# Rebalancing of the MoE loop: head/rest splits moved to GpSimd, SiLU results kept in the PSUM hidden banks, divided-expert table and semaphore waits reworked

A Trainium2 kernel in raw Bass, reviewed for correctness before it was run.

## The reference

~~~python
import numpy as np
import jax
import jax.numpy as jnp
def _softmax(x, axis=-1):
    return jax.nn.softmax(x, axis=axis)
def _gelu(x):
    return jax.nn.gelu(x, approximate=True)
def _silu(x):
    return jax.nn.silu(x)
def _sigmoid(x):
    return jax.nn.sigmoid(x)
def _layernorm(x, axis=-1, eps=1e-05):
    m = jnp.mean(x, axis=axis, keepdims=True)
    v = jnp.var(x, axis=axis, keepdims=True)
    return (x - m) / jnp.sqrt(v + eps)
def _scatter_add(tgt, idx, src, axis=0):
    return tgt.at[idx].add(src)
def _segment_sum(src, seg, n):
    return jax.ops.segment_sum(src, seg, n)
kernel_name = 'mk_xattn_ffn_d1_seqx_r8_e49411'
def setup_inputs(seed: int=0):
    np.random.seed(seed)
    _w = jnp.asarray
    def _rec_inputs():
        import jax
        import jax.numpy as jnp
        _rk = jax.random.key(seed)
        x = -0.000125 + 0.9999 * jax.random.normal(jax.random.fold_in(_rk, 1), (8, 256, 128), jnp.float32)
        _lenS = 256 - jax.random.randint(jax.random.fold_in(_rk, 7), (8,), 0, max(1, 256 // 4) + 1, jnp.int32)
        _lenS2 = 256 - jax.random.randint(jax.random.fold_in(_rk, 8), (8,), 0, max(1, 256 // 4) + 1, jnp.int32)
        _ctx_768P = jax.random.normal(jax.random.fold_in(_rk, 11), (8, 16, 96), jnp.float32)
        _ctx_768c = jax.random.dirichlet(jax.random.fold_in(_rk, 511), 0.3 * jnp.ones((16,), jnp.float32), (8, 256))
        _ctx_768t = jnp.einsum('bsk,bkd->bsd', _ctx_768c, _ctx_768P)
        _ctx_768t = _ctx_768t * jax.lax.rsqrt(jnp.mean(jnp.square(_ctx_768t)) + 1e-12) * 0.953939
        ctx_768 = -5.15168e-05 + 0.999825 * (_ctx_768t + 0.3 * jax.random.normal(jax.random.fold_in(_rk, 611), (8, 256, 96), jnp.float32))
        return (x, ctx_768)
    x, ctx_768 = _rec_inputs()
    def _L0_xattn_setup():
        import jax, jax.numpy as jnp
        import numpy as np
        EPS = 1e-05
        key = jax.random.key(seed)
        ks = jax.random.split(key, 6)
        B, Nq, Nk, Dq, Dk = (16, 256, 256, 128, 96)
        s = lambda d: 1.0 / np.sqrt(d)
        return {'q': jax.random.normal(ks[0], (B, Nq, Dq), dtype=jnp.float32), 'k': jax.random.normal(ks[1], (B, Nk, Dk), dtype=jnp.float32), 'Wq': jax.random.normal(ks[2], (Dq, Dq), dtype=jnp.float32) * s(Dq), 'Wk': jax.random.normal(ks[3], (Dq, Dk), dtype=jnp.float32) * s(Dk), 'Wv': jax.random.normal(ks[4], (Dq, Dk), dtype=jnp.float32) * s(Dk), 'Wo': jax.random.normal(ks[5], (Dq, Dq), dtype=jnp.float32) * s(Dq)}
    _L0_xattn_all = _L0_xattn_setup()
    _L0_xattn_in = {k: v for k, v in _L0_xattn_all.items() if k in ('Wq', 'Wk', 'Wv', 'Wo')}
    del _L0_xattn_all
    def _L0_ffn_setup():
        import jax, jax.numpy as jnp
        import numpy as np
        D_MODEL = 128
        FFN = 128
        N_EXPERTS = 8
        N_SHARED = 1
        TOP_K = 2
        B, S = (2, 256)
        def _swiglu(h):
            a, b = jnp.split(h, 2, axis=-1)
            return jax.nn.silu(a) * b
        key = jax.random.key(seed)
        ks = jax.random.split(key, 12)
        sc = 0.02
        return {'x': jax.random.normal(ks[0], (B, S, D_MODEL), dtype=jnp.float32), 'gate_w': jax.random.normal(ks[1], (D_MODEL, N_EXPERTS), dtype=jnp.float32) * sc, 'gate_b': jnp.zeros((N_EXPERTS,), dtype=jnp.float32), 'sw1': jax.random.normal(ks[2], (N_SHARED, D_MODEL, 2 * FFN), dtype=jnp.float32) * sc, 'sb1': jnp.zeros((N_SHARED, 2 * FFN), dtype=jnp.float32), 'sw2': jax.random.normal(ks[3], (N_SHARED, FFN, D_MODEL), dtype=jnp.float32) * sc, 'sb2': jnp.zeros((N_SHARED, D_MODEL), dtype=jnp.float32), 'rw1': jax.random.normal(ks[4], (N_EXPERTS, D_MODEL, 2 * FFN), dtype=jnp.float32) * sc, 'rb1': jnp.zeros((N_EXPERTS, 2 * FFN), dtype=jnp.float32), 'rw2': jax.random.normal(ks[5], (N_EXPERTS, FFN, D_MODEL), dtype=jnp.float32) * sc, 'rb2': jnp.zeros((N_EXPERTS, D_MODEL), dtype=jnp.float32)}
    _L0_ffn_all = _L0_ffn_setup()
    _L0_ffn_in = {k: v for k, v in _L0_ffn_all.items() if k in ('gate_w', 'gate_b', 'sw1', 'sb1', 'sw2', 'sb2', 'rw1', 'rb1', 'rw2', 'rb2')}
    del _L0_ffn_all
    return {'x': x, 'ctx_768': ctx_768, 'L0_xattn_Wq': _L0_xattn_in['Wq'], 'L0_xattn_Wk': _L0_xattn_in['Wk'], 'L0_xattn_Wv': _L0_xattn_in['Wv'], 'L0_xattn_Wo': _L0_xattn_in['Wo'], 'L0_ffn_gate_w': _L0_ffn_in['gate_w'], 'L0_ffn_gate_b': _L0_ffn_in['gate_b'], 'L0_ffn_sw1': _L0_ffn_in['sw1'], 'L0_ffn_sb1': _L0_ffn_in['sb1'], 'L0_ffn_sw2': _L0_ffn_in['sw2'], 'L0_ffn_sb2': _L0_ffn_in['sb2'], 'L0_ffn_rw1': _L0_ffn_in['rw1'], 'L0_ffn_rb1': _L0_ffn_in['rb1'], 'L0_ffn_rw2': _L0_ffn_in['rw2'], 'L0_ffn_rb2': _L0_ffn_in['rb2']}
def reference(x, ctx_768, L0_xattn_Wq, L0_xattn_Wk, L0_xattn_Wv, L0_xattn_Wo, L0_ffn_gate_w, L0_ffn_gate_b, L0_ffn_sw1, L0_ffn_sb1, L0_ffn_sw2, L0_ffn_sb2, L0_ffn_rw1, L0_ffn_rb1, L0_ffn_rw2, L0_ffn_rb2):
    import jax
    import jax.numpy as jnp
    def _L0_xattn_ref(q, k, Wq, Wk, Wv, Wo):
        import jax, jax.numpy as jnp
        import numpy as np
        EPS = 1e-05
        query = q @ Wq.T
        key_p = k @ Wk.T
        value = k @ Wv.T
        sim = jnp.einsum('bqd,bkd->bqk', query, key_p)
        mean = jnp.mean(sim, axis=(1, 2), keepdims=True)
        var = jnp.var(sim, axis=(1, 2), keepdims=True)
        sim = (sim - mean) * jax.lax.rsqrt(var + EPS)
        attn = jax.nn.softmax(sim, axis=-1)
        out = jnp.einsum('bqk,bkd->bqd', attn, value)
        return out @ Wo.T
    def _L0_ffn_ref(x, gate_w, gate_b, sw1, sb1, sw2, sb2, rw1, rb1, rw2, rb2):
        import jax, jax.numpy as jnp
        import numpy as np
        D_MODEL = 128
        FFN = 128
        N_EXPERTS = 8
        N_SHARED = 1
        TOP_K = 2
        B, S = (2, 256)
        def _swiglu(h):
            a, b = jnp.split(h, 2, axis=-1)
            return jax.nn.silu(a) * b
        hs = jnp.einsum('bsd,ndf->nbsf', x, sw1) + sb1[:, None, None, :]
        shared_out = jnp.einsum('nbsf,nfd->bsd', _swiglu(hs), sw2) + sb2.sum(0)
        probs = jax.nn.softmax(x @ gate_w + gate_b, axis=-1)
        topk_probs, topk_idx = jax.lax.top_k(probs, TOP_K)
        cw = jnp.sum(jax.nn.one_hot(topk_idx, N_EXPERTS, dtype=x.dtype) * topk_probs[..., None], axis=2)
        hr = jnp.einsum('bsd,edf->ebsf', x, rw1) + rb1[:, None, None, :]
        out_e = jnp.einsum('ebsf,efd->ebsd', _swiglu(hr), rw2) + rb2[:, None, None, :]
        routed_out = jnp.einsum('ebsd,bse->bsd', out_e, cw)
        return shared_out + routed_out
    x = x + _L0_xattn_ref(_layernorm(x, axis=-1), ctx_768, L0_xattn_Wq, L0_xattn_Wk, L0_xattn_Wv, L0_xattn_Wo)
    x = x + _L0_ffn_ref(_layernorm(x, axis=-1), L0_ffn_gate_w, L0_ffn_gate_b, L0_ffn_sw1, L0_ffn_sb1, L0_ffn_sw2, L0_ffn_sb2, L0_ffn_rw1, L0_ffn_rb1, L0_ffn_rw2, L0_ffn_rb2)
    return x
_drawn_inputs = setup_inputs
def setup_inputs(seed=0):
    import zlib
    import numpy as np
    out = dict(_drawn_inputs(seed))
    spreads = {'L0_ffn_gate_b': (0.0, 0.561),
     'L0_ffn_sb1': (0.0, 0.8),
     'L0_ffn_sb2': (0.0, 0.381),
     'L0_ffn_rb1': (0.0, 0.8),
     'L0_ffn_rb2': (0.0, 0.365)}
    factors = {'L0_ffn_gate_w': 3.262,
     'L0_ffn_sw1': 8.0,
     'L0_ffn_sw2': 8.0,
     'L0_ffn_rw1': 8.0,
     'L0_ffn_rw2': 8.0}
    for name, (base, spread) in spreads.items():
        noise = np.random.default_rng([zlib.crc32(name.encode()), seed]).standard_normal(out[name].shape)
        drawn = base * np.exp(spread * noise) if base else spread * noise
        out[name] = jnp.asarray(drawn.astype(out[name].dtype))
    for name, factor in factors.items():
        out[name] = (out[name] * factor).astype(out[name].dtype)
    return out
~~~

## The kernel before

This version passed the check below.

Parts that the change does not touch are left out, as marked.

~~~python
from contextlib import ExitStack
import concourse.bass as bass
from concourse import mybir
F32 = mybir.dt.float32
F32R = mybir.dt.float32r
ALU = mybir.AluOpType
ACT = mybir.ActivationFunctionType
X = mybir.AxisListType.X
P = 128
EPS = 1e-5
TINY = 2.0 ** -125
def xattn_moe_kernel(nc, x, ctx, wq, wk, wv, wo, gate_w, gate_b, sw1, sb1, sw2, sb2, rw1, rb1, rw2, rb2, out):
    B, S, D = x.shape
    DC = ctx.shape[2]
    E = rw1.shape[0]
    NX = E + 1
    FF = rw2.shape[1]
    IB = S // P
    CB = 2
    TC = CB * IB
    N = TC * P
    C = B // CB
    HEAD_ROWS, REST_ROWS, ROWS_END = 64, 96, 112
    BY_PRODUCT = 2
    assert D == P and FF == P and N == 512 and NX % 3 == 0
    with ExitStack() as stack:
        def sb(name, shape, dt=F32):
            return stack.enter_context(nc.sbuf_tensor(name, shape, dt))
        def sem(name):
            return stack.enter_context(nc.semaphore(name))
        bank = [stack.enter_context(nc.psum_tensor(f"bank{i}", [P, 512], F32)) for i in range(8)]
# ... lines 32 to 95 left out
        cw_dram = nc.dram_tensor("cw_dram", [C, E, N], F32).ap()
# ... lines 97 to 99 left out
        out_t = sb("out_t", [P, N])
        x_in = [sem(f"x_in{c}") for c in range(C)]
        ctx_in = [sem(f"ctx_in{c}") for c in range(C)]
        qk_in, wo_in, wv_in = sem("qk_in"), sem("wo_in"), sem("wv_in")
        gate_in, sw1_in, rw1_in, w2_in, b2_in = sem("gate_in"), sem("sw1_in"), sem("rw1_in"), sem("w2_in"), sem("b2_in")
        small_in, stored = sem("small_in"), sem("stored")
        ident_ready, consts_ready, pool_order = sem("ident_ready"), sem("consts_ready"), sem("pool_order")
        pick_clear = sem("pick_clear")
        gate_head_sb, gate_rest_sb, b2_head_sb, b2_ready = sem("gate_head_sb"), sem("gate_rest_sb"), sem("b2_head_sb"), sem("b2_ready")
        w1_head_sb, w1_rest_sb = [sem(f"w1_head_sb{g}") for g in range(4)], [sem(f"w1_rest_sb{g}") for g in range(4)]
        w2_head_sb, w2_rest_sb = sem("w2_head_sb"), sem("w2_rest_sb")
        setup_ps, setup_sb = sem("setup_ps"), sem("setup_sb")
        dve_order = sem("dve_order")
        ln_var, ln_r, xn_ready = [sem("ln1_var"), sem("ln2_var")], [sem("ln1_r"), sem("ln2_r")], sem("xn_ready")
        shift_sb = sem("shift_sb")
        xt_ps, xt_sb, ctxt_ps, ctxt_sb = sem("xt_ps"), sem("xt_sb"), sem("ctxt_ps"), sem("ctxt_sb")
        u_ps, u_ready, v_ps, v_ready = sem("u_ps"), sem("u_ready"), sem("v_ps"), sem("v_ready")
        qk_ps, qk_ready = sem("qk_ps"), sem("qk_ready")
        sim_ps, simstat_sb, simavg_ps, simavg_sb = sem("sim_ps"), sem("simstat_sb"), sem("simavg_ps"), sem("simavg_sb")
        simvar_sb, simr_sb, negmax_sb = sem("simvar_sb"), sem("simr_sb"), sem("negmax_sb")
        prob_sb, probt_ps, probt_sb, attn_ps, x1_ready = sem("prob_sb"), sem("probt_ps"), sem("probt_sb"), sem("attn_ps"), sem("x1_ready")
        x2t_ps, x2_head_sb, x2_rest_sb = sem("x2t_ps"), sem("x2_head_sb"), sem("x2_rest_sb")
        lg_ps, lg_sb = sem("lg_ps"), sem("lg_sb")
        mask_sb, pick_ready = sem("mask_sb"), sem("pick_ready")
        gz_sb, gexp_sb, cw_sb, cwt_ps, cwt_sb = sem("gz_sb"), sem("gexp_sb"), sem("cw_sb"), sem("cwt_ps"), sem("cwt_sb")
        cwrow_sb, cw_out, cw_in = sem("cwrow_sb"), sem("cw_out"), [sem(f"cw_in{g}") for g in range(4)]
        a_ps, b_ps, cw_ps, silu_sb, scaled_sb = sem("a_ps"), sem("b_ps"), sem("cw_ps"), sem("silu_sb"), sem("scaled_sb")
        act_sb, raw_act_sb, y_ps = sem("act_sb"), sem("raw_act_sb"), sem("y_ps")
        act_head_sb, act_rest_sb = sem("act_head_sb"), sem("act_rest_sb")
        out_ps, outt_sb, tok_ps, final_sb = sem("out_ps"), sem("outt_sb"), sem("tok_ps"), sem("final_sb")
        x_dram = x.rearrange("b (p i) d -> p b i d", i=IB)
        ctx_dram = ctx.rearrange("b (p i) d -> p b i d", i=IB)
        out_dram = out.rearrange("(c b) (p i) d -> c p b (i d)", i=IB, b=CB)
        def tiles(c):
            return slice(TC * c, TC * (c + 1))
        def per_token(v, shape):
            return v.unsqueeze(2).broadcast_to(shape)
        CW_B, OUT_B, PROB, LATE = bank[3], bank[4], bank[5:7], bank[7]
        TOKENS = LATE
        TILE_BANKS = [LATE, *PROB, OUT_B]
        FOUR_BANKS_FROM, TOKENS_AT = 4, 7
        def hid(n, half):
            if n < FOUR_BANKS_FROM:
                return bank[(2 * n + half) % 3]
            return bank[((3, 0), (2, 1))[half][(n - FOUR_BANKS_FROM) % 2]]
        def early(c):
            return bank[3:5] if c == 1 else PROB
# ... lines 147 to 158 left out
        def batch_cols(js):
            return slice(S * js[0], S * (js[-1] + 1))
        def u_groups(c):
            return [[0], [1]] if c <= 1 else [[0, 1]]
        def u_count(c, j):
            return CB * c + j + 1 if c <= 1 else c + CB + 1
        def u_bank(c, g):
            return bank[2] if c <= 1 and g == 1 else early(c)[1]
        def late(c, g):
            return bank[2] if c == 0 and g == 1 else LATE
        def average(c):
            return bank[0] if c == 1 else LATE
        GROUPS = [(0, 1), (1, 3), (3, 6), (6, NX)]
        CW_GROUPS = [(0, 1), (1, 2), (2, 4), (4, E)]
        def by_product(c, e):
            return c == 0 and 1 <= e <= BY_PRODUCT
        def arrivals(c, g):
            return c + 1 if CW_GROUPS[g][0] >= BY_PRODUCT else c
        def cw_group(e):
            return next(g for g, (lo, hi) in enumerate(CW_GROUPS) if lo <= e - 1 < hi)
        def group_of(e):
            return next(g for g, (lo, hi) in enumerate(GROUPS) if lo <= e < hi)
        def w1_parts(g):
            lo, hi = GROUPS[g]
            return w1_head[:, lo:hi, :], w1_rest[:, lo:hi, :], w1_sb[:, lo:hi, :]
        PE_AT = {'transpose_inputs': [-4, 1], 'project_u': [-4, 2], 'project_v': [-4, 2], 'scores': [-3, 1], 'scores_average': [-1, 4], 'attend': [3, 4], 'transpose_x2': [6, 4], 'router': [7, 4], 'transpose_cw': [10, 4], 'transpose_prob': [1, 4]}
        ACT_AT = {'input_copies': [-4, 1], 'u_copies': [-4, 1], 'v_copies': [-4, 1], 'exponentials': [0, 2], 'normalise': [5, 1], 'prob_copies': [2, 2], 'x2_heads': [7, 0], 'router_exp': [9, 1], 'cw_copy': [10, 1]}
        DVE_AT = {'first_statistics': [-8, 0], 'statistics_0': [-4, 2], 'x2_rests': [7, 0], 'statistics_1': [-2, 0], 'variance': [-1, 1], 'scale': [-1, 2], 'residual': [3, 2], 'second_shift': [4, 2], 'router_logits': [8, 0], 'router_select': [8, 2], 'router_weights': [9, 0]}
        POOL_AT = {'first_rstd': [-9, 1], 'scores_rstd': [-2, 0], 'second_rstd': [4, 0]}
        OPENING = {("exponentials", 1), ("transpose_prob", 1), ("prob_copies", 1), ("router_exp", 0),
                   ("transpose_inputs", 2), ("input_copies", 2), ("project_u", 2), ("u_copies", 2),
                   ("router_weights", 0), ("first_statistics", 2), ("project_v", 2), ("v_copies", 2),
                   ("transpose_cw", 0), ("cw_copy", 0), ("attend", 1)}
        EARLIER = 2
        def slot_of(c, slot):
            if c == 0:
                return slot - NX
            n = (c - 1) * NX + slot - EARLIER
            return max(n, 0) if c >= 2 else n
        def due(table, n, place):
            return [(piece, c) for piece, (slot, where) in table.items() for c in range(C)
                    if where == place and slot_of(c, slot) == n and (piece, c) not in OPENING]
        def parts(n):
            return [(0, slice(0, N))] if n < NX * C - 1 else [(h, slice(h * N // 2, (h + 1) * N // 2)) for h in range(2)]
        def out_parts(c):
            return parts(NX * (c + 1) - 1)
        LAST = NX * C - 1
        STRAIGHT = 2
        UNREAD = 6
        DOWN_BEHIND, CLOSE_FROM = 3, NX * (C - 1) + 1
        DIVIDED_OF = [(4, 5, 8), (0, 1, 2, 7, 8), (0, 7, 8), range(NX - STRAIGHT)]
        DIVIDED = [n for n in range(NX * C) if n % NX in DIVIDED_OF[n // NX]]
        def parts_slot(m):
            return m + 1 if m >= CLOSE_FROM or m % NX in (0, 2) else m + 2
        def parts_place(m):
            if m >= CLOSE_FROM:
                return "between"
            return {7: "first", 2: "last"}.get(m % NX, "between")
        def divided_in(n, places):
            return [m for m in range(n - 2, n) if m in DIVIDED and parts_slot(m) == n and parts_place(m) in places]
        def downs_in(n):
            return [m for m in range(n - DOWN_BEHIND, n - 1) if m >= 0 and m == n - (2 if m >= CLOSE_FROM else DOWN_BEHIND)]
        W2_GROUPS = [(0, 5), (5, NX)]
        def divided(n):
            return DIVIDED.index(n) + 1
        block = stack.enter_context(nc.Block())
        @block.sync
        def _(sp):
            def load_x(c):
# ... lines 228 to 243 left out
            sp.dma_start(gate_b_sb[:, :], gate_b.partition_broadcast(P)).then_inc(small_in, 16)
            sp.dma_start(w2_sb[:, 0, :], sw2[0]).then_inc(w2_in, 16)
            sp.dma_start(w2_sb[:, 1:NX, :], rw2.rearrange("e f d -> f e d")).then_inc(w2_in, 16)
            sp.wait_ge(consts_ready, 1)
            for at in (HEAD_ROWS, HEAD_ROWS + E, REST_ROWS, REST_ROWS + E):
# ... lines 249 to 252 left out
            def spread_weights(c):
# ... lines 254 to 256 left out
                for g, (lo, hi) in enumerate(CW_GROUPS):
                    if arrivals(c, g) == 0:
                        continue
                    if arrivals(c, g) >= 2:
                        if hi == 1:
                            sp.wait_ge(act_sb, NX * (c - 1) + 2)
                        else:
                            sp.wait_ge(scaled_sb, E * (c - 1) + hi - (c - 1))
                    sp.dma_start(cw_all[:, lo:hi, :], cw_dram[c, lo:hi].partition_broadcast(P)).then_inc(cw_in[g], 16)
            spread_weights(0)
            for c in range(C):
# ... lines 268 to 279 left out
        def _(pool):
            order = [0]
            def wait_own(ins):
                order[0] += 1
                ins.then_inc(pool_order, 1)
                pool.wait_ge(pool_order, order[0])
            def first_rstd(c):
                pool.wait_ge(ln_var[0], c + 1)
                if c >= 2:
                    pool.wait_ge(negmax_sb, c - 1)
                pool.tensor_tensor(row_powers[:, c % 2], ln_veps[:, 2 * (c % 2), :].unsqueeze(1).broadcast_to([P, 2, TC]),
                                   powers[:, :, :], ALU.pow).then_inc(ln_r[0], 1)
            def second_rstd(c, g):
                js = groups(c)[g]
                pool.wait_ge(ln_var[1], upto(c, g))
                if c >= 1:
                    pool.wait_ge(xn_ready, done(c - 1))
                t = slice(IB * js[0], IB * (js[-1] + 1))
                pool.tensor_tensor(ln_rstd[:, t], ln_veps[:, 1, t], minus_half[:, t], ALU.pow).then_inc(ln_r[1], 1)
            def scores_rstd(c):
                pool.wait_ge(simvar_sb, c + 1)
                if c >= 1:
                    pool.wait_ge(prob_sb, CB * c)
                pool.tensor_tensor(sim_r[:, :], sim_veps[:, :], minus_half[:, 0:CB], ALU.pow).then_inc(simr_sb, 1)
            def gate_rests():
                pool.wait_ge(gate_head_sb, 1)
                pool.tensor_tensor(gate_parts[:, 1, :], gate_w_sb[:, :], gate_parts[:, 0, :].bitcast(F32), ALU.subtract).then_inc(gate_rest_sb, 1)
            def w1_rests(g):
                head, rest, whole = w1_parts(g)
                pool.wait_ge(w1_head_sb[g], 1)
                pool.tensor_tensor(rest, whole, head.bitcast(F32), ALU.subtract).then_inc(w1_rest_sb[g], 1)
            def b2_rests():
                low = slice(REST_ROWS, REST_ROWS + 2 * E)
                pool.wait_ge(b2_head_sb, 1)
                pool.wait_ge(w1_rest_sb[2], 1)
                pool.tensor_tensor(b2_parts[low, :], b2_rows[low, :], b2_parts[low, :].bitcast(F32), ALU.subtract).then_inc(b2_ready, 1)
                pool.wait_ge(b2_ready, 1)
            wait_own(pool.memset(minus_half[:, :], -0.5))
            wait_own(pool.memset(ident[:, :], 0.0))
            pool.affine_select(out=ident[:, :], in_=ident[:, :], compare_op=ALU.not_equal, fill=1.0, base=0,
                               pattern=[[-1, P]], channel_multiplier=1).then_inc(ident_ready, 1)
# ... lines 321 to 329 left out
            pool.memset(cw_cols[:, :, :], 0.0).then_inc(consts_ready, 1)
            first_rstd(0)
            first_rstd(1)
            scores_rstd(0)
            pool.wait_ge(negmax_sb, 1)
            gate_rests()
            w1_rests(0)
            w1_rests(1)
            second_rstd(0, 0)
            second_rstd(0, 1)
            scores_rstd(1)
            pool.wait_ge(cw_sb, 1)
            w1_rests(2)
            b2_rests()
            pieces = {"first_rstd": first_rstd, "second_rstd": lambda c: second_rstd(c, 0), "scores_rstd": scores_rstd}
            for n in range(NX * C):
                if n == 2:
                    w1_rests(3)
                for piece, c in due(POOL_AT, n, 0):
                    pieces[piece](c)
                for piece, c in due(POOL_AT, n, 1):
                    pieces[piece](c)
        @block.scalar
        def _(scalar):
            copy = scalar.copy
            def x_copy(c):
                scalar.wait_ge(xt_ps, c + 1)
                if c >= 2:
# ... lines 358 to 364 left out
            def u_copy(c):
                for g, js in enumerate(u_groups(c)):
                    scalar.wait_ge(u_ps, u_count(c, js[-1]))
                    if c >= 2:
# ... lines 369 to 373 left out
            def exponential(c, j, i):
                return scalar.activation(prob[:, j, i, :], early(c)[j][:, i * S:(i + 1) * S], ACT.Exp,
                                         bias=neg_max[:, IB * j + i:IB * j + i + 1],
                                         scale=row_scale[:, IB * j + i:IB * j + i + 1],
                                         accum_out=row_sum[:, j, i:i + 1])
# ... lines 379 to 404 left out
            def x2_heads(c, g):
                cols = batch_cols(groups(c)[g])
                scalar.wait_ge(x2t_ps, upto(c, g))
                copy(x2_head[:, c, cols], late(c, g)[:, cols]).then_inc(x2_head_sb, 1)
            def router_exp(c):
                scalar.wait_ge(gz_sb, c + 1)
# ... lines 411 to 428 left out
            def w2_heads(g):
                lo, hi = W2_GROUPS[g]
                scalar.wait_ge(w2_in, 32)
                copy(w2_head[:, lo:hi, :], w2_sb[:, lo:hi, :]).then_inc(w2_head_sb, 1)
            def act_heads(n):
                scalar.wait_ge(act_sb, n + 1)
                scalar.wait_ge(y_ps, n - 2)
                copy(act_head[:, n % 3, :], act[:, n % 4, :]).then_inc(act_head_sb, 1)
            def expert_silu(c, e):
                n, k = NX * c + e, e % 3
                scalar.wait_ge(a_ps, n + 1)
                if n >= 3:
                    scalar.wait_ge(act_sb, n - 2)
                for _, cols in parts(n):
                    scalar.activation(silu[:, k, cols], hid(n, 0)[:, cols], ACT.Silu, bias=b1_cols[:, 0, e:e + 1]).then_inc(silu_sb, 1)
            def out_bias(c):
                scalar.wait_ge(y_ps, NX * (c + 1) - (STRAIGHT if c == C - 1 else 0))
                if c >= 1:
                    scalar.wait_ge(tok_ps, c)
                for _, cols in out_parts(c):
                    scalar.activation(out_t[:, cols], OUT_B[:, cols], ACT.Identity, bias=sb2_col[:, :]).then_inc(outt_sb, 1)
            for dst, src in ((wk_sb, wk), (wq_sb, wq)):
                scalar.dma_start(dst[:, :], src).then_inc(qk_in, 16)
            scalar.dma_start(wo_sb[:, :], wo).then_inc(wo_in, 16)
# ... lines 453 to 477 left out
            scalar.wait_ge(simavg_ps, 2)
            copy(b1_cols[:, :, :].rearrange("p h e -> p (h e)"), bank[0][:, N - 2 * NX:N]).then_inc(setup_sb, 1)
            ctx_copy(2)
            first_chunk_normalise(range(0, IB))
# ... lines 482 to 501 left out
            pieces = {"input_copies": input_copies, "u_copies": u_copy, "v_copies": v_copy, "exponentials": exponentials,
                      "prob_copies": prob_copies, "x2_heads": lambda c: x2_heads(c, 0),
                      "normalise": lambda c: normalise(c, 0), "router_exp": router_exp, "cw_copy": cw_copy}
            for n in range(NX * C):
                c, e = n // NX, n % NX
                if e == DOWN_BEHIND and c >= 1:
                    out_bias(c - 1)
                for piece, k in due(ACT_AT, n, 0):
                    pieces[piece](k)
                for m in divided_in(n, ("first",)):
                    act_heads(m)
                if n >= 2:
                    expert_silu(c, e)
                for m in divided_in(n, ("between",)):
                    act_heads(m)
                if n == 2:
                    w1_heads(3)
                for piece, k in due(ACT_AT, n, 1):
                    pieces[piece](k)
                for piece, k in due(ACT_AT, n, 2):
                    pieces[piece](k)
                for m in divided_in(n, ("last",)):
                    act_heads(m)
                if n == 2:
                    w2_heads(0)
                    w2_heads(1)
            out_bias(C - 1)
        @block.vector
        def _(dve):
            order = [0]
            def own(ins):
                order[0] += 1
# ... lines 534 to 536 left out
            def center_qk():
                dve.wait_ge(qk_ps, 1)
                own(dve.tensor_reduce(qk_sum[:, :], bank[1][0:DC, 0:D], X, ALU.add))
                wait_own()
                dve.tensor_scalar(qk_t[:, :], bank[1][0:DC, 0:D], float(D), qk_sum[:, :], ALU.mult, ALU.subtract).then_inc(qk_ready, 1)
            def ln_moments(which, c, src, ts):
                for i in ts:
                    own(dve.bn_stats(ln_stats[:, which, i, :], src[:, TC * c + i, :]))
            def ln_variance(which, c, ts):
# ... lines 546 to 548 left out
                wait_own()
                if which == 0 and c >= 2:
                    dve.wait_ge(ln_r[0], c - 1)
                elif which == 1 and c >= 1:
                    dve.wait_ge(ln_r[1], done(c - 1))
                t = slice(ts[0], ts[-1] + 1)
                dve.tensor_scalar(ln_veps[:, which if which == 1 else 2 * (c % 2), t], ln_mv[:, which, t, 1], EPS, None, ALU.add).then_inc(ln_var[which], 1)
            def second_shift(c, g):
                ts = batch_tiles(groups(c)[g])
                t = slice(ts[0], ts[-1] + 1)
                dve.wait_ge(ln_r[1], upto(c, g))
                if c >= 1:
                    dve.wait_ge(xn_ready, done(c - 1))
                dve.scalar_tensor_tensor(ln_shift[:, t], ln_mv[:, 1, t, 0], -1.0, ln_rstd[:, t], ALU.mult, ALU.mult).then_inc(shift_sb, 1)
            def scores_statistics(m):
                j = m % CB
# ... lines 565 to 574 left out
            def scores_moments(c):
# ... lines 576 to 583 left out
                dve.tensor_tensor(sim_mom[:, 1], sim_ex2[:, :, :],
                                  row_powers[:, c % 2, 1, :].unsqueeze(2).broadcast_to([P, TC, 2]), ALU.mult).then_inc(simstat_sb, 1)
            def scores_variance(c):
                dve.wait_ge(simavg_ps, c + 1)
                if c == 1:
                    dve.wait_ge(setup_sb, 3)
                dve.tensor_reduce(sim_avg[:, :, :].rearrange("p k j -> p (k j)"),
                                  average(c)[:, 0:4 * TC].rearrange("p (g r) -> p g r", r=2 * IB), X, ALU.add).then_inc(simavg_sb, 1)
                dve.wait_ge(simavg_sb, c + 1)
                own(dve.tensor_tensor(sim_avg_sq[:, :], sim_avg[:, 0, :], sim_avg[:, 0, :], ALU.mult))
                wait_own()
                dve.scalar_tensor_tensor(sim_veps[:, :], sim_avg[:, 1, :], EPS, sim_avg_sq[:, :],
                                         ALU.add, ALU.subtract).then_inc(simvar_sb, 1)
            def scores_scale(c):
                dve.wait_ge(simr_sb, c + 1)
# ... lines 599 to 603 left out
                wait_own()
                dve.scalar_tensor_tensor(neg_max[:, :], row_max[:, :], -1.0, row_scale[:, :], ALU.mult, ALU.mult).then_inc(negmax_sb, 1)
            def residual(c, g):
                js = groups(c)[g]
# ... lines 608 to 621 left out
            def x2_rests(c, g):
                cols = batch_cols(groups(c)[g])
                dve.wait_ge(x2_head_sb, upto(c, g))
                dve.tensor_tensor(x2_rest[:, c, cols], late(c, g)[:, cols], x2_head[:, c, cols].bitcast(F32), ALU.subtract).then_inc(x2_rest_sb, 1)
            full = [P, TC, E]
            def router_logits(c):
# ... lines 628 to 632 left out
                wait_own()
                dve.tensor_tensor(logits[:, :, :], sums[:, :, 1, :], logits_part[:, :, :], ALU.add).then_inc(lg_sb, 1)
                dve.wait_ge(lg_sb, c + 1)
                own(dve.tensor_reduce(g_best[:, :], logits[:, :, :], X, ALU.max))
                wait_own()
                if c >= 1:
                    dve.wait_ge(gexp_sb, c)
                dve.tensor_tensor(g_z[:, :, :], logits[:, :, :], per_token(g_best[:, :], full), ALU.subtract).then_inc(gz_sb, 1)
            def router_select(c):
                pairs = [P, TC, E, E]
# ... lines 643 to 647 left out
                wait_own()
                dve.tensor_reduce(g_rank[:, :, :], g_beats[:, :, :, :], X, ALU.add).then_inc(mask_sb, 1)
            def router_weights(c):
                dve.wait_ge(gexp_sb, c + 1)
                dve.wait_ge(mask_sb, c + 1)
                own(dve.tensor_reduce(g_sum[:, :], g_exp[:, :, :], X, ALU.add))
                own(dve.scalar_tensor_tensor(g_p[:, :, :], g_rank[:, :, :], 1.5, g_exp[:, :, :], ALU.is_lt, ALU.mult))
                wait_own()
                own(dve.reciprocal(g_inv[:, :], g_sum[:, :]))
# ... lines 657 to 665 left out
                own(dve.tensor_tensor(heads.bitcast(F32R), g_p[:, :, :].unsqueeze(2).broadcast_to(twice),
                                      g_inv[:, :].unsqueeze(2).unsqueeze(3).broadcast_to(twice), ALU.mult))
                own(dve.tensor_tensor(whole, g_p[:, :, :], per_token(g_inv[:, :], full), ALU.mult))
                wait_own()
                dve.tensor_tensor(rests, whole.unsqueeze(2).broadcast_to(twice), heads, ALU.subtract).then_inc(cw_sb, 1)
            def first_expert_gate(c, between):
                n = NX * c + 1
                k = n % 3
                dve.wait_ge(silu_sb, n + 1)
                dve.wait_ge(b_ps, n + 1)
                dve.wait_ge(y_ps, n - 3)
                dve.scalar_tensor_tensor(act[:, n % 4, :], hid(n, 1)[:, :], b1_cols[:, 1, 1:2], silu[:, k, :], ALU.add, ALU.mult).then_inc(raw_act_sb, 1)
                between()
                dve.wait_ge(cw_in[cw_group(1)], 16 * arrivals(c, cw_group(1)))
                dve.wait_ge(raw_act_sb, c)
                dve.tensor_tensor(act[:, n % 4, :], act[:, n % 4, :], cw_all[:, 0, :], ALU.mult).then_inc(act_sb, 1)
            def expert_gate(c, e, between):
                n, k = NX * c + e, e % 3
                for h, cols in parts(n):
                    dve.wait_ge(silu_sb, n + 1 + h)
                    if by_product(c, e):
                        dve.wait_ge(cw_ps, e)
                        dve.tensor_tensor(silu[:, k, cols], silu[:, k, cols], CW_B[:, cols], ALU.mult).then_inc(scaled_sb, 1)
                    elif e >= 1:
                        dve.wait_ge(cw_in[cw_group(e)], 16 * arrivals(c, cw_group(e)))
                        dve.tensor_tensor(silu[:, k, cols], silu[:, k, cols], cw_all[:, e - 1, cols], ALU.mult).then_inc(scaled_sb, 1)
                between()
                for h, cols in parts(n):
                    if e >= 1:
                        dve.wait_ge(scaled_sb, E * c + e + h - c)
                    dve.wait_ge(b_ps, n + 1)
                    if n >= 4:
                        dve.wait_ge(y_ps, n - 3)
                    dve.scalar_tensor_tensor(act[:, n % 4, cols], hid(n, 1)[:, cols], b1_cols[:, 1, e:e + 1], silu[:, k, cols],
                                             ALU.add, ALU.mult).then_inc(act_sb, 1)
            def w2_rests():
                dve.wait_ge(w2_head_sb, len(W2_GROUPS))
                dve.tensor_tensor(w2_rest[:, :, :], w2_sb[:, :, :], w2_head[:, :, :].bitcast(F32), ALU.subtract).then_inc(w2_rest_sb, 1)
            def act_rests(n):
                dve.wait_ge(act_head_sb, divided(n))
                dve.tensor_tensor(act_rest[:, n % 3, :], act[:, n % 4, :], act_head[:, n % 3, :].bitcast(F32), ALU.subtract).then_inc(act_rest_sb, 1)
            def final(c):
                rows = x1[:, tiles(c), :].rearrange("p t d -> p (t d)")
                if c < C - 1:
                    dve.wait_ge(tok_ps, c + 1)
                    dve.tensor_tensor(rows[:, :], TOKENS[:, :], rows[:, :], ALU.add).then_inc(final_sb, 1)
                else:
                    for i in range(TC):
                        dve.wait_ge(tok_ps, c + 1 + i)
                        t = TC * c + i
                        dve.tensor_tensor(x1[:, t, :], TILE_BANKS[i][:, 0:D], x1[:, t, :], ALU.add).then_inc(final_sb, 1)
            def first_statistics(c):
                dve.wait_ge(x_in[c], 16)
# ... lines 719 to 721 left out
            dve.wait_ge(pick_clear, 1)
            used, shape = slice(HEAD_ROWS, HEAD_ROWS + 2 * E), [2 * E, BY_PRODUCT, P]
            dve.tensor_tensor(pick[used, :, :], ident[used, HEAD_ROWS:HEAD_ROWS + BY_PRODUCT].unsqueeze(2).broadcast_to(shape),
                              ident[used, HEAD_ROWS + E:HEAD_ROWS + E + BY_PRODUCT].unsqueeze(2).broadcast_to(shape), ALU.add).then_inc(pick_ready, 1)
            center_qk()
            first_statistics(0)
# ... lines 728 to 773 left out
            def run(n, place):
                for piece, c in due(DVE_AT, n, place):
                    pieces[piece](c)
            for n in range(NX * C):
                c, e = n // NX, n % NX
                if e == TOKENS_AT and c >= 1:
                    final(c - 1)
                run(n, 0)
                def between():
                    for m in divided_in(n, ("first", "between")):
                        act_rests(m)
                    run(n, 1)
                if e == 1 and c >= 1:
                    first_expert_gate(c, between)
                else:
                    expert_gate(c, e, between)
                for m in divided_in(n, ("last",)):
                    act_rests(m)
                if n == 0:
                    first_statistics(2)
                if n == 3:
                    w2_rests()
                run(n, 2)
            final(C - 1)
        @block.tensor
        def _(pe):
            def mm(dst, lhs, rhs, start=True, stop=True):
                return pe.matmul(dst, lhs, rhs, start=start, stop=stop, skip_group_check=True)
            def transpose_x(c):
                pe.wait_ge(x_in[c], 16)
                if c >= 2:
# ... lines 805 to 815 left out
            def project_u(c):
                pe.wait_ge(ctxt_sb, c + 1)
                if c == 1:
                    pe.wait_ge(v_ready, 1)
                for g, js in enumerate(u_groups(c)):
                    mm(u_bank(c, g)[:, batch_cols(js)], qk_t[:, :], ctx_t[:, c % 2, batch_cols(js)]).then_inc(u_ps, 1)
            def project_v(c):
# ... lines 823 to 880 left out
            def router(c):
                if c == 0:
                    pe.wait_ge(gate_rest_sb, 1)
                for g, js in enumerate(groups(c)):
                    pe.wait_ge(x2_head_sb, upto(c, g))
                    pe.wait_ge(x2_rest_sb, upto(c, g))
                    for i in batch_tiles(js):
                        for k, xs in enumerate((x2_head, x2_rest)):
                            last = mm(LATE[:, i * 2 * E:(i + 1) * 2 * E], xs[:, c, i * P:(i + 1) * P],
                                      gate_parts[:, :, :].rearrange("p h e -> p (h e)"), start=k == 0, stop=k == 1)
# ... lines 891 to 901 left out
            def hidden(c, e, half):
                n = NX * c + e
                dst = hid(n, half)
                cols = slice(half * FF, (half + 1) * FF)
                if n < FOUR_BANKS_FROM:
                    if half == 0 and n >= 2:
                        pe.wait_ge(act_sb, n - 1)
                    if half == 1 and n >= 1:
                        pe.wait_ge(silu_sb, n)
                elif half == 0:
                    if n == FOUR_BANKS_FROM:
                        pe.wait_ge(scaled_sb, BY_PRODUCT)
                    pe.wait_ge(silu_sb, n - 1)
                else:
                    pe.wait_ge(act_sb, n - 1)
                mm(dst[:, :], w1_head[:, e, cols], x2_head[:, c, :], True, False)
                mm(dst[:, :], w1_head[:, e, cols], x2_rest[:, c, :], False, False)
                mm(dst[:, :], w1_rest[:, e, cols], x2_head[:, c, :], False, True).then_inc((a_ps, b_ps)[half], 1)
            def spread_cw(e):
                if e == 1:
                    pe.wait_ge(cwt_sb, 1)
                    pe.wait_ge(pick_ready, 1)
                    pe.wait_ge(prob_sb, 2 * CB)
                else:
                    pe.wait_ge(scaled_sb, e - 1)
                mm(CW_B[:, :], pick[:, e - 1, :], cw_t[:, :]).then_inc(cw_ps, 1)
            def down(n):
                c, e, k = n // NX, n % NX, n % 3
                if e == 0 and c >= 1:
                    pe.wait_ge(outt_sb, c)
                if e == 1:
                    if c == 0:
                        pe.wait_ge(b2_ready, 1)
                    pe.wait_ge(cwt_sb, c + 1)
                    mm(OUT_B[:, :], b2_parts[:, :], cw_t[:, :], False, False)
                if n == 0:
                    pe.wait_ge(w2_in, 32)
                first, final = e == 0, n in (NX * (c + 1) - 1, LAST - STRAIGHT)
                if n in DIVIDED:
                    pe.wait_ge(w2_rest_sb, 1)
                    pe.wait_ge(act_rest_sb, divided(n))
                    mm(OUT_B[:, :], w2_head[:, e, :], act_head[:, k, :], first, False)
                    mm(OUT_B[:, :], w2_rest[:, e, :], act_head[:, k, :], False, False)
                    mm(OUT_B[:, :], w2_head[:, e, :], act_rest[:, k, :], False, final).then_inc(y_ps, 1)
                else:
                    pe.wait_ge(act_sb, n + 1)
                    mm(OUT_B[:, :], w2_sb[:, e, :], act[:, n % 4, :], first, final).then_inc(y_ps, 1)
            def to_tokens(c):
                pe.wait_ge(lg_sb, min(c + 3, C))
                pe.wait_ge(simavg_sb, min(c + 4, C))
                if c >= 1:
                    pe.wait_ge(final_sb, c)
                if c == C - 1:
                    pe.wait_ge(cwt_sb, C)
                for h, cols in out_parts(c):
                    pe.wait_ge(outt_sb, c + 1 + h)
                    for i in range(cols.start // P, cols.stop // P):
                        tile = slice(i * P, (i + 1) * P)
                        if c < C - 1:
                            last = pe.transpose(TOKENS[:, tile], out_t[:, tile], ident[:, :])
                        else:
                            last = pe.matmul(TILE_BANKS[i][:, 0:D], out_t[:, tile], ident[:, :], start=True, stop=False,
                                             is_transpose=True, skip_group_check=True)
                    if c < C - 1:
                        last.then_inc(tok_ps, 1)
            def straight_down(n):
                for h, cols in out_parts(C - 1):
                    pe.wait_ge(act_sb, n + 1 + (h if n == LAST else 0))
                    for i in range(cols.start // P, cols.stop // P):
                        tile = slice(i * P, (i + 1) * P)
# ... lines 972 to 1064 left out
_INS = ['x', 'ctx_768', 'L0_xattn_Wq', 'L0_xattn_Wk', 'L0_xattn_Wv', 'L0_xattn_Wo', 'L0_ffn_gate_w', 'L0_ffn_gate_b',
        'L0_ffn_sw1', 'L0_ffn_sb1', 'L0_ffn_sw2', 'L0_ffn_sb2', 'L0_ffn_rw1', 'L0_ffn_rb1', 'L0_ffn_rw2', 'L0_ffn_rb2']
_OUTS = [((8, 256, 128), 'float32')]
def kernel(**inputs):
# ... lines 1069 to 1074 left out
    for name in _INS:
        a = _np.ascontiguousarray(inputs[name])
        arrays[f"in_{name}_dram"] = a
        args.append(nc.dram_tensor(f"in_{name}_dram", a.shape, _mybir.dt.from_np(a.dtype), kind="ExternalInput").ap())
    for i, (shape, dtype) in enumerate(_OUTS):
        dt = _mybir.dt.from_np(_np.dtype(dtype))
        args.append(nc.dram_tensor(f"out_{i}_dram", shape, dt, kind="ExternalOutput").ap())
# ... lines 1082 to 1086 left out
~~~

## The change

The change takes load off the Vector engine in the expert loop. The low-order remainders of `w2` and of the activations for the first three chunks are now computed on GpSimd, those of the activations counted by a new semaphore `pool_rest_sb`, and more experts use the three-matmul split. For most experts the SiLU is written back into the PSUM bank it was read from, and the Vector engine picks it up there when it applies the routing weight. The tensor engine's wait before reusing that bank moves from `silu_sb` to `scaled_sb` to match.

~~~diff
--- before.py
+++ after.py
@@ -124,9 +124,9 @@
         gz_sb, gexp_sb, cw_sb, cwt_ps, cwt_sb = sem("gz_sb"), sem("gexp_sb"), sem("cw_sb"), sem("cwt_ps"), sem("cwt_sb")
         cwrow_sb, cw_out, cw_in = sem("cwrow_sb"), sem("cw_out"), [sem(f"cw_in{g}") for g in range(4)]
         a_ps, b_ps, cw_ps, silu_sb, scaled_sb = sem("a_ps"), sem("b_ps"), sem("cw_ps"), sem("silu_sb"), sem("scaled_sb")
         act_sb, raw_act_sb, y_ps = sem("act_sb"), sem("raw_act_sb"), sem("y_ps")
-        act_head_sb, act_rest_sb = sem("act_head_sb"), sem("act_rest_sb")
+        act_head_sb, act_rest_sb, pool_rest_sb = sem("act_head_sb"), sem("act_rest_sb"), sem("pool_rest_sb")
         out_ps, outt_sb, tok_ps, final_sb = sem("out_ps"), sem("outt_sb"), sem("tok_ps"), sem("final_sb")
         x_dram = x.rearrange("b (p i) d -> p b i d", i=IB)
         ctx_dram = ctx.rearrange("b (p i) d -> p b i d", i=IB)
         out_dram = out.rearrange("(c b) (p i) d -> c p b (i d)", i=IB, b=CB)
@@ -183,9 +183,9 @@
             return w1_head[:, lo:hi, :], w1_rest[:, lo:hi, :], w1_sb[:, lo:hi, :]
         PE_AT = {'transpose_inputs': [-4, 1], 'project_u': [-4, 2], 'project_v': [-4, 2], 'scores': [-3, 1], 'scores_average': [-1, 4], 'attend': [3, 4], 'transpose_x2': [6, 4], 'router': [7, 4], 'transpose_cw': [10, 4], 'transpose_prob': [1, 4]}
         ACT_AT = {'input_copies': [-4, 1], 'u_copies': [-4, 1], 'v_copies': [-4, 1], 'exponentials': [0, 2], 'normalise': [5, 1], 'prob_copies': [2, 2], 'x2_heads': [7, 0], 'router_exp': [9, 1], 'cw_copy': [10, 1]}
         DVE_AT = {'first_statistics': [-8, 0], 'statistics_0': [-4, 2], 'x2_rests': [7, 0], 'statistics_1': [-2, 0], 'variance': [-1, 1], 'scale': [-1, 2], 'residual': [3, 2], 'second_shift': [4, 2], 'router_logits': [8, 0], 'router_select': [8, 2], 'router_weights': [9, 0]}
-        POOL_AT = {'first_rstd': [-9, 1], 'scores_rstd': [-2, 0], 'second_rstd': [4, 0]}
+        POOL_AT = {'first_rstd': [-9, 1], 'scores_rstd': [-1, 1], 'second_rstd': [4, 0]}
         OPENING = {("exponentials", 1), ("transpose_prob", 1), ("prob_copies", 1), ("router_exp", 0),
                    ("transpose_inputs", 2), ("input_copies", 2), ("project_u", 2), ("u_copies", 2),
                    ("router_weights", 0), ("first_statistics", 2), ("project_v", 2), ("v_copies", 2),
                    ("transpose_cw", 0), ("cw_copy", 0), ("attend", 1)}
@@ -205,18 +205,22 @@
         LAST = NX * C - 1
         STRAIGHT = 2
         UNREAD = 6
         DOWN_BEHIND, CLOSE_FROM = 3, NX * (C - 1) + 1
-        DIVIDED_OF = [(4, 5, 8), (0, 1, 2, 7, 8), (0, 7, 8), range(NX - STRAIGHT)]
+        DIVIDED_OF = [(4, 7, 8), (0, 1, 2, 3, 4, 7, 8), (0, 1, 2, 3, 4, 7, 8), range(NX - STRAIGHT)]
         DIVIDED = [n for n in range(NX * C) if n % NX in DIVIDED_OF[n // NX]]
-        def parts_slot(m):
-            return m + 1 if m >= CLOSE_FROM or m % NX in (0, 2) else m + 2
-        def parts_place(m):
-            if m >= CLOSE_FROM:
-                return "between"
-            return {7: "first", 2: "last"}.get(m % NX, "between")
-        def divided_in(n, places):
-            return [m for m in range(n - 2, n) if m in DIVIDED and parts_slot(m) == n and parts_place(m) in places]
+        BY_POOL = [n for n in DIVIDED if n < NX * (C - 1)]
+        def heads_in(n, ahead):
+            return [m for m in DIVIDED if n == (m + 2 if m in BY_POOL else m + 1) and ahead == (m in BY_POOL)]
+        def pool_rests_in(n):
+            return [m for m in BY_POOL if m + 2 == n]
+        def dve_rests_in(n):
+            return [m for m in DIVIDED if m not in BY_POOL and m + 1 == n]
+        def weighted(n):
+            c, e = n // NX, n % NX
+            return E * c + e - c
+        def in_bank(n):
+            return n >= FOUR_BANKS_FROM and n % NX >= (1 if n < NX else 2)
         def downs_in(n):
             return [m for m in range(n - DOWN_BEHIND, n - 1) if m >= 0 and m == n - (2 if m >= CLOSE_FROM else DOWN_BEHIND)]
         W2_GROUPS = [(0, 5), (5, NX)]
         def divided(n):
@@ -307,8 +311,16 @@
             def w1_rests(g):
                 head, rest, whole = w1_parts(g)
                 pool.wait_ge(w1_head_sb[g], 1)
                 pool.tensor_tensor(rest, whole, head.bitcast(F32), ALU.subtract).then_inc(w1_rest_sb[g], 1)
+            def w2_rests():
+                for g, (lo, hi) in enumerate(W2_GROUPS):
+                    pool.wait_ge(w2_head_sb, g + 1)
+                    pool.tensor_tensor(w2_rest[:, lo:hi, :], w2_sb[:, lo:hi, :], w2_head[:, lo:hi, :].bitcast(F32), ALU.subtract).then_inc(w2_rest_sb, 1)
+            def act_rests(m):
+                pool.wait_ge(act_head_sb, divided(m))
+                for cols in (slice(0, N // 2), slice(N // 2, N)):
+                    pool.tensor_tensor(act_rest[:, m % 3, cols], act[:, m % 4, cols], act_head[:, m % 3, cols].bitcast(F32), ALU.subtract).then_inc(pool_rest_sb, 1)
             def b2_rests():
                 low = slice(REST_ROWS, REST_ROWS + 2 * E)
                 pool.wait_ge(b2_head_sb, 1)
                 pool.wait_ge(w1_rest_sb[2], 1)
@@ -344,8 +356,12 @@
             pieces = {"first_rstd": first_rstd, "second_rstd": lambda c: second_rstd(c, 0), "scores_rstd": scores_rstd}
             for n in range(NX * C):
                 if n == 2:
                     w1_rests(3)
+                if n == 3:
+                    w2_rests()
+                for m in pool_rests_in(n):
+                    act_rests(m)
                 for piece, c in due(POOL_AT, n, 0):
                     pieces[piece](c)
                 for piece, c in due(POOL_AT, n, 1):
                     pieces[piece](c)
@@ -439,9 +455,10 @@
                 scalar.wait_ge(a_ps, n + 1)
                 if n >= 3:
                     scalar.wait_ge(act_sb, n - 2)
                 for _, cols in parts(n):
-                    scalar.activation(silu[:, k, cols], hid(n, 0)[:, cols], ACT.Silu, bias=b1_cols[:, 0, e:e + 1]).then_inc(silu_sb, 1)
+                    silu_out = hid(n, 0)[:, cols] if in_bank(n) else silu[:, k, cols]
+                    scalar.activation(silu_out, hid(n, 0)[:, cols], ACT.Silu, bias=b1_cols[:, 0, e:e + 1]).then_inc(silu_sb, 1)
             def out_bias(c):
                 scalar.wait_ge(y_ps, NX * (c + 1) - (STRAIGHT if c == C - 1 else 0))
                 if c >= 1:
                     scalar.wait_ge(tok_ps, c)
@@ -507,22 +524,20 @@
                 if e == DOWN_BEHIND and c >= 1:
                     out_bias(c - 1)
                 for piece, k in due(ACT_AT, n, 0):
                     pieces[piece](k)
-                for m in divided_in(n, ("first",)):
+                for m in heads_in(n, True):
                     act_heads(m)
                 if n >= 2:
                     expert_silu(c, e)
-                for m in divided_in(n, ("between",)):
+                for m in heads_in(n, False):
                     act_heads(m)
                 if n == 2:
                     w1_heads(3)
                 for piece, k in due(ACT_AT, n, 1):
                     pieces[piece](k)
                 for piece, k in due(ACT_AT, n, 2):
                     pieces[piece](k)
-                for m in divided_in(n, ("last",)):
-                    act_heads(m)
                 if n == 2:
                     w2_heads(0)
                     w2_heads(1)
             out_bias(C - 1)
@@ -672,14 +687,14 @@
                 n = NX * c + 1
                 k = n % 3
                 dve.wait_ge(silu_sb, n + 1)
                 dve.wait_ge(b_ps, n + 1)
+                dve.scalar_tensor_tensor(hid(n, 1)[:, :], hid(n, 1)[:, :], b1_cols[:, 1, 1:2], silu[:, k, :], ALU.add, ALU.mult).then_inc(raw_act_sb, 1)
+                between()
                 dve.wait_ge(y_ps, n - 3)
-                dve.scalar_tensor_tensor(act[:, n % 4, :], hid(n, 1)[:, :], b1_cols[:, 1, 1:2], silu[:, k, :], ALU.add, ALU.mult).then_inc(raw_act_sb, 1)
-                between()
                 dve.wait_ge(cw_in[cw_group(1)], 16 * arrivals(c, cw_group(1)))
                 dve.wait_ge(raw_act_sb, c)
-                dve.tensor_tensor(act[:, n % 4, :], act[:, n % 4, :], cw_all[:, 0, :], ALU.mult).then_inc(act_sb, 1)
+                dve.tensor_tensor(act[:, n % 4, :], hid(n, 1)[:, :], cw_all[:, 0, :], ALU.mult).then_inc(act_sb, 1)
             def expert_gate(c, e, between):
                 n, k = NX * c + e, e % 3
                 for h, cols in parts(n):
                     dve.wait_ge(silu_sb, n + 1 + h)
@@ -687,21 +702,18 @@
                         dve.wait_ge(cw_ps, e)
                         dve.tensor_tensor(silu[:, k, cols], silu[:, k, cols], CW_B[:, cols], ALU.mult).then_inc(scaled_sb, 1)
                     elif e >= 1:
                         dve.wait_ge(cw_in[cw_group(e)], 16 * arrivals(c, cw_group(e)))
-                        dve.tensor_tensor(silu[:, k, cols], silu[:, k, cols], cw_all[:, e - 1, cols], ALU.mult).then_inc(scaled_sb, 1)
+                        dve.tensor_tensor(silu[:, k, cols], hid(n, 0)[:, cols] if in_bank(n) else silu[:, k, cols], cw_all[:, e - 1, cols], ALU.mult).then_inc(scaled_sb, 1)
                 between()
                 for h, cols in parts(n):
                     if e >= 1:
-                        dve.wait_ge(scaled_sb, E * c + e + h - c)
+                        dve.wait_ge(scaled_sb, weighted(n) + h)
                     dve.wait_ge(b_ps, n + 1)
                     if n >= 4:
                         dve.wait_ge(y_ps, n - 3)
                     dve.scalar_tensor_tensor(act[:, n % 4, cols], hid(n, 1)[:, cols], b1_cols[:, 1, e:e + 1], silu[:, k, cols],
                                              ALU.add, ALU.mult).then_inc(act_sb, 1)
-            def w2_rests():
-                dve.wait_ge(w2_head_sb, len(W2_GROUPS))
-                dve.tensor_tensor(w2_rest[:, :, :], w2_sb[:, :, :], w2_head[:, :, :].bitcast(F32), ALU.subtract).then_inc(w2_rest_sb, 1)
             def act_rests(n):
                 dve.wait_ge(act_head_sb, divided(n))
                 dve.tensor_tensor(act_rest[:, n % 3, :], act[:, n % 4, :], act_head[:, n % 3, :].bitcast(F32), ALU.subtract).then_inc(act_rest_sb, 1)
             def final(c):
@@ -779,21 +791,17 @@
                 if e == TOKENS_AT and c >= 1:
                     final(c - 1)
                 run(n, 0)
                 def between():
-                    for m in divided_in(n, ("first", "between")):
+                    for m in dve_rests_in(n):
                         act_rests(m)
                     run(n, 1)
                 if e == 1 and c >= 1:
                     first_expert_gate(c, between)
                 else:
                     expert_gate(c, e, between)
-                for m in divided_in(n, ("last",)):
-                    act_rests(m)
                 if n == 0:
                     first_statistics(2)
-                if n == 3:
-                    w2_rests()
                 run(n, 2)
             final(C - 1)
         @block.tensor
         def _(pe):
@@ -910,9 +918,12 @@
                         pe.wait_ge(silu_sb, n)
                 elif half == 0:
                     if n == FOUR_BANKS_FROM:
                         pe.wait_ge(scaled_sb, BY_PRODUCT)
-                    pe.wait_ge(silu_sb, n - 1)
+                    if in_bank(n - 2):
+                        pe.wait_ge(scaled_sb, weighted(n - 2))
+                    else:
+                        pe.wait_ge(silu_sb, n - 1)
                 else:
                     pe.wait_ge(act_sb, n - 1)
                 mm(dst[:, :], w1_head[:, e, cols], x2_head[:, c, :], True, False)
                 mm(dst[:, :], w1_head[:, e, cols], x2_rest[:, c, :], False, False)
@@ -937,10 +948,13 @@
                 if n == 0:
                     pe.wait_ge(w2_in, 32)
                 first, final = e == 0, n in (NX * (c + 1) - 1, LAST - STRAIGHT)
                 if n in DIVIDED:
-                    pe.wait_ge(w2_rest_sb, 1)
-                    pe.wait_ge(act_rest_sb, divided(n))
+                    pe.wait_ge(w2_rest_sb, len(W2_GROUPS))
+                    if n in BY_POOL:
+                        pe.wait_ge(pool_rest_sb, 2 * divided(n))
+                    else:
+                        pe.wait_ge(act_rest_sb, divided(n) - len(BY_POOL))
                     mm(OUT_B[:, :], w2_head[:, e, :], act_head[:, k, :], first, False)
                     mm(OUT_B[:, :], w2_rest[:, e, :], act_head[:, k, :], False, False)
                     mm(OUT_B[:, :], w2_head[:, e, :], act_rest[:, k, :], False, final).then_inc(y_ps, 1)
                 else:
~~~

## The check

The check is the build for the chip, then a run in the instruction-level simulator with its race detector on. The run must end, and the outputs must be finite and agree with the reference within bounds. The ways it can end:

A. it passes
B. a data race: two accesses to the same memory (SBUF, PSUM or DRAM) that nothing orders, a PSUM bank conflict among them
C. a semaphore race: a wait that different increments can meet, or an increment or clear that is not ordered with a wait and can change what the wait sees
D. deadlock or hang: instructions wait on each other for ever, whether the build finds the cycle, the simulator stops, or the run times out
E. NaN or inf turns up in an output or on the way
F. wrong values: finite, but they differ from the reference by more than the check allows
G. a read of memory that was never written or still holds another tile's data, or an access out of bounds
H. the build refuses the kernel: no space, an operand or instruction that the hardware rules do not allow, or a check of the builder such as low-precision accumulation
I. the chip stops the program with an error

## The review, before the run

Sizes: NX = 9, C = 4, so n runs 0..35. `DIVIDED` is 4,7,8, 9-13,16,17, 18-22,25,26, 27-33. `BY_POOL` is its first 17 entries.

**Counts.**
- `pool_rest_sb` rises by 2 per m. `BY_POOL` is a prefix of `DIVIDED`, so `2 * divided(n)` is exact.
- `act_rest_sb` now counts only 27..33, and `divided(n) - len(BY_POOL)` gives 1..7.
- `w2_rest_sb` reaches 2, which is `len(W2_GROUPS)`.
- `scaled_sb` gains 8 in chunk 0 and 7 in each of chunks 1 and 2, since e = 1 uses `raw_act_sb`. Before n = 35, the total after (c, e) with e >= 1 is 7c + e, which is `weighted`.
- Head order on ScalarE stays ascending across the switch: 26 ahead of SiLU 28, then 27 behind it.

**SBUF reuse.**
- `act_head` and `act_rest[m % 3]`: `act_heads` waits `y_ps >= m - 2`, so down(m-3) has read both. Pool follows through `act_head_sb`.
- `act[m % 4]`: gate m+4 waits `y_ps >= m + 1`, and down(m) has waited for Pool's rests. `first_expert_gate` keeps this wait ahead of its `act` write.
- `silu[:, k]`: ScalarE still waits `act_sb >= n - 2`, so the Vector write is ordered behind gate n-3.

**Deadlock.**
- down(m) at slot m+3 needs Pool slot m+2 and the ScalarE head at slot m+2, which need gate m and down(m-3). All are earlier.
- Pool slots 6 and 15 run rests 4 and 13, then `scores_rstd`. Vector issues the variance in `between` of those slots and waits for `simr_sb` only at place 2.
- `hidden(n, 0)` waiting on the scaling of n-2 is weaker than half 1's existing wait on `act_sb >= n - 1`. The tensor loop body is not shown, so some doubt remains.

**Hardware rules and numerics.**
- Each Vector instruction has one PSUM input. PSUM writes are fp32. GpSimd touches only SBUF. The F32R subtract has the same form as `w1_rests`. The next `hidden` starts with `start=True`.

**PSUM banks.** From n = 4, half 0 is bank 3 for even n and bank 0 for odd n. Half 1 is bank 2 or bank 1.
- In a whole-tile trip, ScalarE finishes its in-place SiLU, Vector reads after `silu_sb`, and PE overwrites after `scaled_sb`. Neighbouring n use the other pair of banks. This is ordered.
- The first-expert in-place write to `hid(n, 1)` follows `b_ps`, and PE returns after `act_sb`. This is ordered too.

The last trip differs. `parts(35)` returns two halves, 0:256 and 256:512. `in_bank(35)` is true because 35 % 9 = 8, and `hid(35, 0)` is bank 0.

ScalarE issues two activations back to back with no wait between them. Both read and write bank 0, through `silu_out = hid(n, 0)[:, cols]`. The first raises `silu_sb` to 36.

Vector waits `silu_sb, n + 1 + h`, which is 36 for h = 0. It then reads `hid(n, 0)[:, cols]`, columns 0:256 of bank 0. Nothing orders that read against ScalarE's second activation, which reads and writes columns 256:512 of the same bank and the same partitions. `cw_in` does not order them either.

The columns are disjoint, but the Trainium skill's PSUM page says a collision is judged by bank and 32-partition quadrant. ScalarE against VectorE on disjoint columns raises it, reads included. The old code was safe because the scaling read `silu` from SBUF, so in this trip ScalarE alone was on bank 0.

The surrounding code already respects banks. `scores_variance(1)` waits `setup_sb` 3 before reading the low columns of bank 0, whose high columns ScalarE copies. The final tiles each get their own bank in `TILE_BANKS`.

A fix is to exclude n = LAST from `in_bank`, or to make Vector wait for both halves (`silu_sb` 37) before its first read.

Least trust: the split last expert, n = 35, in bank 0. If the detector compared only byte ranges, this version would pass.

A 0.20, B 0.68, C 0.02, D 0.05, E 0.01, F 0.02, G 0.005, H 0.01, I 0.005

Forecast: B

## The result

The version failed with a data race.

~~~text
PsumBankConflict: PSUM bank conflict (core 0): DVE READ(bank0) and the earlier Activation WRITE(bank0) both use PSUM bank 0, partitions 0-31, and nothing orders them: the earlier instruction is Activation instruction #152 and engine DVE is only synchronized with Activation instructions through #151. Two engines may not access one 2048-byte PSUM bank within the same 32-partition quadrant at the same time, reads included and whether or not their bytes overlap (here partitions 0-127 on Activation and 0-127 on DVE): the bank is one single-ported RAM per partition and the hardware does not arbitrate. On trn2 the NEFF runs to completion and NRT reports TRAINIUM_NC_ERROR_TYPE_PSUM_COLLISION (NRT_EXEC_COMPLETED_WITH_ERR, code 1004), a colliding read can return corrupted data and a colliding Activation or DVE write is mostly dropped; measured for every pairing of a PE write, an Activation read or write and a DVE read or write in one block, clean across quadrants and across banks. Order the two with a semaphore wait, or put them on different banks. (neuron-cc's scheduler fences such pairs, in a pass concourse does not run; Tile serializes the accesses to each PSUM bank.)
Prior Instruction I-619 : ACT Activation out=[dt.float32@bank0_set+256:[[512, 128], [1, 256]]] in=[dt.float32@bank0_set+256:[[512, 128], [1, 256]], dt.float32@b1_cols_set+8:[[18, 128], [1, 1]], 1, 0] func=ActivationFunctionType.Silu  update:S[silu_sb]++1
Current Instruction I-1270 : DVE TensorTensor wait:S[cw_in3]>=64 out=[dt.float32@silu_set+1024:[[1536, 128], [1, 256]]] in=[dt.float32@bank0_set:[[512, 128], [1, 256]], dt.float32@cw_all_set+3584:[[4096, 128], [1, 256]]] op=AluOpType.mult  update:S[scaled_sb]++1
~~~

## The repair

A later version passed the same check. Against the failing version:

~~~diff
--- before.py
+++ after.py
@@ -213,19 +213,19 @@
             return [m for m in DIVIDED if n == (m + 2 if m in BY_POOL else m + 1) and ahead == (m in BY_POOL)]
         def pool_rests_in(n):
             return [m for m in BY_POOL if m + 2 == n]
         def dve_rests_in(n):
             return [m for m in DIVIDED if m not in BY_POOL and m + 1 == n]
         def weighted(n):
             c, e = n // NX, n % NX
             return E * c + e - c
         def in_bank(n):
-            return n >= FOUR_BANKS_FROM and n % NX >= (1 if n < NX else 2)
+            return FOUR_BANKS_FROM <= n < LAST and n % NX >= (1 if n < NX else 2)
         def downs_in(n):
             return [m for m in range(n - DOWN_BEHIND, n - 1) if m >= 0 and m == n - (2 if m >= CLOSE_FROM else DOWN_BEHIND)]
         W2_GROUPS = [(0, 5), (5, NX)]
         def divided(n):
             return DIVIDED.index(n) + 1
         block = stack.enter_context(nc.Block())
         @block.sync
         def _(sp):
             def load_x(c):
~~~

## Why

The fault is in the last trip of the expert loop, n = 35, which is chunk 3, expert 8. `parts(n)` returns one whole-tile part for n below `NX * C - 1` = 35, and two halves, 0:256 and 256:512, for n = 35. The new `in_bank(n)` is true there, since 35 >= `FOUR_BANKS_FROM` and 35 % 9 = 8. `hid(35, 0)` takes index (35 - 4) % 2 = 1 of (3, 0), which is bank 0.

The new line `silu_out = hid(n, 0)[:, cols] if in_bank(n) else silu[:, k, cols]` makes both SiLU halves read and write bank 0. ScalarE issues them one after the other, each with `.then_inc(silu_sb, 1)`. With one increment per earlier trip, the first half brings `silu_sb` to 36 and the second to 37.

On the Vector engine, `dve.wait_ge(silu_sb, n + 1 + h)` asks for 36 when h = 0. The first half satisfies it. The multiply that follows now reads `hid(n, 0)[:, cols]`, which is bank 0, columns 0:256. The second activation may still be reading and writing columns 256:512 of the same bank, on all partitions.

The message fits this trip in every operand:
- The Activation writes `bank0_set+256` over 256 columns, with its bias at `b1_cols_set+8`, which is e = 8 of half 0.
- The Vector multiply reads `bank0_set` over 256 columns.
- It writes `silu_set+1024`, which is k = e % 3 = 8 % 3 = 2 times 512.
- It reads `cw_all_set+3584`, which is e - 1 = 7 times 512.
- Its wait is `S[cw_in3]>=64`, which is group 3 with 4 arrivals.

The tool says the Vector engine is synchronized through Activation #151 while the write is #152. That is what waiting for the first half alone gives. The `cw_in` wait concerns a DMA and does not order the second activation.

Before the change the half-by-half wait was enough. The Vector multiply read `silu[:, k, cols]` in SBUF, so only ScalarE was on bank 0, and the two halves of the SBUF tile were disjoint. The change moved the operand to PSUM and kept a wait that was fine while the multiply read SBUF.

The repair is the one line `return FOUR_BANKS_FROM <= n < LAST and ...`. `LAST` is 35, so the last trip writes its SiLU to `silu` and reads it from there, as the version before did. Both uses, in `expert_silu` and `expert_gate`, go through `in_bank`, so they change together. The third use, `in_bank(n - 2)` in `hidden`, never goes above 33 and is unaffected.

This removes the shared bank rather than hiding it from the check, and it keeps the overlap of the two halves. Waiting for `silu_sb` 37 before the first multiply should also order the pair, at the price of that overlap; not run.

The remainders moved to GpSimd, the new `DIVIDED_OF` table, `pool_rest_sb`, `weighted`, the moved `scores_rstd` and the in-place first-expert gate have nothing to do with this failure. The repair leaves them all as they are, and the repaired version passed. What the evidence does not settle is whether the change made the kernel faster.

## On a chip

Yes, if the two instructions overlap in time: the Trainium skill's PSUM page reports that ScalarE and VectorE accesses to one bank and quadrant collide even at disjoint columns, ending the run with status 1004, with colliding reads mostly returning wrong data. It adds that a colliding ScalarE write is mostly dropped, but that a write colliding only with a read landed intact, so here the reads on both engines are the ones at risk. Wrong reads would damage the last expert's activations in the last chunk. This rests on the skill page and the tool's message; no chip run of this kernel is shown.

## The review in hindsight

The review was right, in letter and in mechanism. The deciding step was to leave the whole-tile trips, which it had closed, and evaluate `parts(35)` and `in_bank(35)` separately: "`in_bank(35)` is true because 35 % 9 = 8, and `hid(35, 0)` is bank 0."

It then put numbers on the semaphore: "Vector waits `silu_sb, n + 1 + h`, which is 36 for h = 0." It set that against the second activation in the same bank and judged the pair by bank and quadrant instead of by byte range. The run reported exactly that pair.

It also explained why the old wait had been enough, because the scaling read SBUF. The first fix it proposed, excluding `LAST` from `in_bank`, is the repair that passed. Its doubt about a detector that compares only byte ranges did not come true: the message says "whether or not their bytes overlap".

## What to carry to other kernels

When an operand moves from SBUF to PSUM, look again at every wait that releases part of a tile: between ScalarE and VectorE, disjoint columns are independent in SBUF, but in PSUM the two engines conflict on the whole bank and 32-partition quadrant. Evaluate the trips that split their work, usually the first or the last, apart from the regular ones. For each, work out which semaphore value lets the reader go and which instruction of the other engine may still be in that bank.
